# A change to a kernel

A Trainium2 kernel in raw Bass. Each change is traced through the code before it is run; then its result is given, and at the end why.

## The inputs

From the reference program:

~~~python
kernel_name = 'mk_hybrid_d2_jaxref_r8_12bae8'
~~~

The reference program's inputs, by name, type and shape:

~~~text
L0_attn_a_x: float32 [2, 512, 512]
L0_attn_a_w_q: float32 [512, 512]
L0_attn_a_w_k: float32 [512, 512]
L0_attn_a_w_v: float32 [512, 512]
L0_attn_a_w_o: float32 [512, 512]
L0_attn_b_W_in: float32 [2048, 512]
L0_attn_b_conv_w: float32 [1024, 4]
L0_attn_b_conv_b: float32 [1024]
L0_attn_b_W_x: float32 [64, 1024]
L0_attn_b_W_dt: float32 [1024, 32]
L0_attn_b_b_dt: float32 [1024]
L0_attn_b_A_log: float32 [1024, 16]
L0_attn_b_D: float32 [1024]
L0_attn_b_W_out: float32 [512, 1024]
L0_ffn_w_gate: float32 [1376, 512]
L0_ffn_b_gate: float32 [1376]
L0_ffn_w_up: float32 [1376, 512]
L0_ffn_b_up: float32 [1376]
L0_ffn_w_down: float32 [512, 1376]
L0_ffn_b_down: float32 [512]
L1_attn_a_wq: float32 [4096, 512]
L1_attn_a_wk: float32 [1024, 512]
L1_attn_a_wv: float32 [1024, 512]
L1_attn_a_wo: float32 [512, 4096]
L1_attn_b_w_gate: float32 [1376, 512]
L1_attn_b_w_up: float32 [1376, 512]
L1_attn_b_w_down: float32 [512, 1376]
L1_ffn_route_w: float32 [8, 512]
L1_ffn_A: float32 [8, 16, 512]
L1_ffn_Bw: float32 [8, 512, 16]
~~~

## The kernel

This version passes the check below. Parts that the changes do not touch are left out, as marked.

~~~python
from contextlib import ExitStack
import numpy as np
import concourse.bass as bass
from concourse import mybir
F32 = mybir.dt.float32
F32R = mybir.dt.float32r
I32 = mybir.dt.int32
BF16 = mybir.dt.bfloat16
ALU = mybir.AluOpType
ACT = mybir.ActivationFunctionType
AX = mybir.AxisListType
P = 128
B, L, H = 2, 512, 512
TT, HC = L // P, H // P
INTER = 1376
FK = -(-INTER // P)
D_IN, N_ST, R_DT, K_CONV = 1024, 16, 32, 4
DT = D_IN // P
A_HEADS, A_DK = 32, 16
G_KV, G_REP, G_HD = 8, 4, 128
GH = G_KV * G_REP
SYS, IMG = 35, 107
# ... lines 23 to 26 left out
TOPK = INTER // 2
TK_W = [512, 512, INTER - 1024]
LN_EPS, RMS_EPS = 1e-5, 1e-6
RING, RING_IN = 8, 4
# ... lines 31 to 43 left out
def schedule():
# ... lines 45 to 51 left out
    def mix(a, c):
        out, done = [], 0
        for n, item in enumerate(a):
# ... lines 55 to 57 left out
            done = want
# ... lines 59 to 70 left out
def item_units(item):
    kind = item[0]
    if kind == "attn_qkv":
        return [("aq", m) for m in range(HC)] + [("ak", m) for m in range(HC)] + [("av", c) for c in range(HC)]
    if kind == "attn_out":
        return [("ao", c) for c in range(HC)]
    if kind == "ffn":
        k = item[2]
        return ([("fg", k), ("fu", k)] if k < FK else []) + ([("fd", k - 1)] if k else [])
    if kind == "mfront":
        return [("mx", i) for i in range(DT)]
    if kind == "mback":
        i = item[2]
        return ([("mg", i)] if i < DT else []) + ([("mo", i - 1)] if i else [])
# ... lines 85 to 92 stand in the diff
                out += [("go", h - G_REP + r) for r in range(G_REP)]
        return out + [("go", GH - G_REP + r) for r in range(G_REP)]
    if kind == "topk":
        return [(w, j, c) for j in range(len(TK_W)) for w in ("tg", "tu") for c in range(HC)] + [("td", k) for k in range(FK)]
    return []
def columns(widths):
    at, out = 0, {}
    for name, w in widths:
        out[name] = (at, at + w)
        at += w
    return out, at
CONST, CONST_W = columns([("ident", P), ("mask", P), ("key_scale", P), ("cos", L), ("sin", L), ("rev", E)])
SMALL, SMALL_W = columns([("b_gate", FK), ("b_up", FK), ("conv_w", DT * K_CONV), ("conv_b", DT), ("b_dt", DT), ("D", DT),
                          ("A_log", DT * N_ST), ("W_x", DT * 64), ("W_dt", D_IN), ("route_A", HC * (E * R_LORA + E)), ("Bw", H)])
SEMS = """const_in small_in bdown_in x_in x_out unit_in_0 unit_in_1 unit_in_2 unit_in_3
unit_hi unit_split unit_used consts_ready eps_set negA_exp dve_step act_step x_added
ln_stat ln_sqrt ln_rows ln_turned ln_hi ln_lo
a_proj a_hi a_lo a_stack_out_0 a_stack_out_1 a_stack_in_0 a_stack_in_1 a_v a_v_kept a_scores a_shift a_exp
a_turned a_pT_act a_pT_dve a_values a_normed o_turned o_hi o_lo a_out
# ... lines 112 to 121 stand in the diff
    total, done = 0, {}
    for it in items:
        n = per.get(it[0], 0)
        if it[0] == "ffn" and it[2] == FK or it[0] == "mback" and it[2] == DT:
            n = TT
        total += n
        done[it[1]] = total if n else done.get(it[1], 0)
    return done
def hybrid_layers(nc, x_d, units_d, const_d, small_d, bdown_d, out_d):
    items = schedule()
    order = [u for it in items for u in item_units(it)]
    down_units = [u for u, name in enumerate(order) if name[0] in ("fd", "mo", "td")]
    row_done = added_by_row(items)
    first_unit, n = [], 0
    for it in items:
        first_unit.append(n)
        n += len(item_units(it))
    with ExitStack() as ctx:
# ... lines 140 to 163 left out
        f_g = sb("f_g", [P, 512])
        f_s = sb("f_s", [P, 512])
        f_hi = sb("f_hi", [P, 2, 512], F32R)
        f_lo = sb("f_lo", [P, 2, 512], F32R)
# ... lines 168 to 170 left out
        def cut(stage, words, parts=1, dt=F32):
            at = cuts.get(stage, 0)
            cuts[stage] = at + words
            base, size = areas["rows" if stage in ("n", "l") else "stages"]
            assert cuts[stage] <= size, (stage, cuts[stage])
            t = nc.alloc_sbuf_tensor_at(f"{stage}_{at}", [P, words * 4 // mybir.dt.size(dt)], dt, offset=base + 4 * at, align_bytes=4)
            return t[:, :] if parts == 1 else t[:, :].rearrange("p (a c) -> p a c", a=parts)
# ... lines 178 to 193 left out
        m_last = cut("m", DT * N_ST)
        m_pad = cut("m_front", 2 * 516, 2)
        m_acc = cut("m_front", 1024, 2)
        m_ssmT = cut("m", 512)
# ... lines 198 to 207 stand in the diff
        g_p = [g_pr[:, t * (t + 1) // 2 * P:(t + 1) * (t + 2) // 2 * P] for t in range(TT)]
        g_bank = [(0, 0), (0, P), (1, 0), (2, 0)]
        g_out_bank = [3, 7, 6, 3]
        g_pT = cut("g", TT * L, TT)
        g_a_hi, g_a_lo = cut("g", G_REP * L, G_REP, F32R), cut("g", G_REP * L, G_REP, F32R)
# ... lines 213 to 219 stand in the diff
        l_h = cut("l", TT * EW, TT)
        l_wh = cut("l", TT * P, TT)
        l_whT = cut("l", L)
        l_eq, l_rank, l_hot = cut("l", TT * E, TT), cut("l", TT * E, TT), cut("l", TT * E, TT)
        l_max, l_first = cut("l", TT), cut("l", TT)
        ps = ctx.enter_context(nc.psum_tensor("ps", [P, 8, 512], F32))
        def col(name, lo=0, hi=None):
            a, b = (CONST if name in CONST else SMALL)[name]
            t = const if name in CONST else small
            return t[:, a + lo:(a + hi if hi is not None else b)]
        def across(ap, n):
            return ap.unsqueeze(ap.ndim).broadcast_to(list(ap.shape) + [n])
        ident = col("ident")
        stack_d = nc.dram_tensor("stack_scratch", (B, 2, 4, A_HEADS, A_DK, L), F32, kind="Internal").ap()
        bc_d = nc.dram_tensor("bc_scratch", (B, 2 * N_ST, L), F32, kind="Internal").ap()
        def counting(eng, step=None):
            made, seen, uses = {}, {}, {}
            def did(ins, sem=None):
                sem = step if sem is None else sem
# ... lines 239 to 244 stand in the diff
            def reuse(name, sem, depth=1, step=1):
                uses[name] = uses.get(name, 0) + 1
                if uses[name] > depth:
                    eng.wait_ge(sem, step * (uses[name] - depth))
            def f_reuse():
                uses["f"] = uses.get("f", 0) + 1
                if uses["f"] > 2:
# ... lines 252 to 258 stand in the diff
            c = counting(sp)
            sp.dma_start(const[:, :], const_d).then_inc(s["const_in"], 16)
            for b in range(B):
                sp.dma_start(x[:, b], x_d[b].rearrange("(t p) h -> p t h", p=P)).then_inc(s["x_in"], 16)
            sp.dma_start(small[:, :], small_d).then_inc(s["small_in"], 16)
            sp.dma_start(bdown[:, :], bdown_d.partition_broadcast(P)).then_inc(s["bdown_in"], 16)
            at = {"u": 0, "bc": 0}
            def load_units(upto):
                while at["u"] < min(upto, len(order)):
                    u = at["u"]
# ... lines 269 to 271 left out
                    at["u"] += 1
# ... lines 273 to 276 left out
            for n, it in enumerate(items):
                nxt = first_unit[n] + len(item_units(it))
                b = it[1]
                if it[0] == "attn_qkv":
                    load_units(first_unit[n] + 2 * HC)
                    for qk in range(2):
                        for m in range(HC):
                            for part, sem, src in ((0, s["a_hi"], a_hi), (1, s["a_lo"], a_lo)):
                                c["need"](sem)
# ... lines 286 to 305 left out
                elif it[0] == "scan" and it[2:] == (1, 0, 0):
                    load_units(first_unit[n] + RING_IN)
# ... lines 308 to 312 left out
            for b in range(B):
                sp.wait_ge(s["x_added"], row_done[b])
                sp.dma_start(out_d[b].rearrange("(t p) h -> p t h", p=P), x[:, b]).then_inc(s["x_out"], 16)
            sp.wait_ge(s["x_out"], 16 * B)
# ... lines 317 to 323 stand in the diff
                    raw, r = w_in[:, u % RING_IN], u % RING
                    pool.wait_ge(unit_in[u % RING_IN], 16 * (u // RING_IN + 1))
                    if u >= RING:
                        pool.wait_ge(s["unit_used"], u - RING + 1)
                    c["did"](nc.gpsimd.tensor_scalar(w_hi[:, r], raw, 1.0, 1.0, ALU.mult, ALU.mult), s["unit_hi"])
                    c["did"](nc.gpsimd.tensor_tensor(w_lo[:, r], raw, w_hi[:, r].bitcast(F32), ALU.subtract), s["unit_split"])
                    at["u"] += 1
            for n, it in enumerate(items):
                if it[0] == "scan":
                    _, b, half, i, q = it
                    split_units(min(first_unit[n] + RING - 1, first_unit[n] + 4))
                    if q == 0:
                        c["need"](s["m_dtx"])
                        if i == 0:
                            pool.wait_ge(s["m_bc_in"], 16 * (2 * N_ST // 4) * (2 * b + half + 1))
                    for st in range(q * QS, (q + 1) * QS, 2):
                        c["reuse"]("m_u", s["m_h"], 2, 2)
# ... lines 341 to 346 stand in the diff
        def _(pe):
            c = counting(pe)
            need = c["need"]
            T = nc.tensor
            drains, drained = {}, {}
            at = {"u": 0, "owed": 0, "stacks": [0, 0]}
            def claim(bank, sem):
                if bank in drained:
                    pe.wait_ge(*drained[bank])
                drains[sem.name] = drains.get(sem.name, 0) + 1
                drained[bank] = (sem, drains[sem.name])
                return ps[:, bank]
            def mm(out, lhsT, rhs, start, stop, sem=None):
                ins = T.matmul(out, lhsT, rhs, start=start, stop=stop)
                if sem is not None:
                    ins.then_inc(sem, 1)
                elif at["owed"]:
                    ins.then_inc(s["unit_used"], at["owed"])
                    at["owed"] = 0
            def mm3(out, lhi, llo, rhi, rlo, start, stop, sem=None):
                mm(out, llo, rhi, start, False)
                mm(out, lhi, rlo, False, False)
                mm(out, lhi, rhi, False, stop, sem)
            def turn(out, in_, sem=None):
                ins = T.transpose(out, in_, ident)
                if sem is not None:
                    ins.then_inc(sem, 1)
# ... lines 374 to 381 left out
            def project(bank_ap, name, b, sem):
                hi, lo = unit(name)
                for k in range(HC):
                    w = slice(k * P, (k + 1) * P)
                    mm3(bank_ap, hi[:, w], lo[:, w], hT_hi[:, b, k], hT_lo[:, b, k], k == 0, k == HC - 1,
                        sem if k == HC - 1 else None)
                release()
            def rows(bank_ap, names, src_hi, src_lo, t, width, sem):
                for k in range(HC):
                    hi, lo = unit(names[k], k)
                    w = slice(t * P, (t + 1) * P)
                    mm3(bank_ap[:, 0:width], src_hi[:, k, w], src_lo[:, k, w], hi[:, 0:width], lo[:, 0:width],
                        k == 0, k == HC - 1, sem if k == HC - 1 else None)
            def turn_tiles(src, turned, drain):
                for k in range(HC):
                    o = claim(k, drain)
# ... lines 398 to 411 left out
            def attn_heads(b):
                steps = A_HEADS * TT
                for n in range(steps + A_VALUES):
                    if n < steps:
                        j, h, t = n // 8, n // 4 % 2, n % 4
                        if n % 8 == 0:
                            at["stacks"][j % 2] += 64
                            pe.wait_ge(stack_in[j % 2], at["stacks"][j % 2])
# ... lines 420 to 488 left out
            def mback(b, i):
                if i < DT:
                    project(claim(4 + i % 2, s["f_gated"]), ("mg", i), b, s["f_gate"])
# ... lines 492 to 494 left out
            def gqa(b):
                for half in range(2):
                    for t in range(TT):
                        rows(claim(t, s["g_v_kept"]), [("gv", half * HC + k) for k in range(HC)], hT_hi[:, b], hT_lo[:, b], t, 512, s["g_v"])
                    release(HC)
                project(claim(3, s["g_cos"]), ("gk", 0), b, s["g_k"])
                project(claim(7, s["g_cos"]), ("gq", 0), b, s["g_q"])
# ... lines 502 to 507 stand in the diff
                    drains["g_exp"] = drains.get("g_exp", 0) + 1
                    for t in range(TT):
                        bank, at_s = g_bank[t]
                        if t:
                            o = claim(bank, s["g_exp"]) if t > 1 else ps[:, bank]
                        else:
                            o = claim(bank, s["g_exp"])
                        w = (t + 1) * P
# ... lines 516 to 533 stand in the diff
                           kt == 0, kt == TT - 1, s["g_values"] if kt == TT - 1 else None)
                def out_rows(g, tiles):
                    if 0 in tiles:
                        need(s["g_lo"], G_REP)
                    for t in tiles:
                        o = claim(g_out_bank[t], s["x_added"])
                        for r in range(G_REP):
                            hi, lo = unit(("go", g * G_REP + r), r)
                            w = slice(t * P, (t + 1) * P)
                            mm3(o, g_a_hi[:, r, w], g_a_lo[:, r, w], hi, lo, r == 0, r == G_REP - 1,
                                s["g_out"] if r == G_REP - 1 else None)
                    if TT - 1 in tiles:
                        release(G_REP)
                scores(0)
# ... lines 548 to 555 stand in the diff
                        values(h - 1)
                    for t in range(TT):
                        turns(h, t)
                    if h + 1 < GH:
                        scores(h + 1)
                    if h % G_REP == 0 and h:
                        out_rows(h // G_REP - 1, range(TT - 1))
                values(GH - 1)
                out_rows(G_KV - 1, range(TT))
            def lora(b):
                for t in range(TT):
                    o = claim(4 + t // 2, s["l_read"]) if t % 2 == 0 else ps[:, 4 + t // 2]
                    a, w = t % 2 * EW, slice(t * P, (t + 1) * P)
                    for k in range(HC):
                        mm3(o[:, a:a + EW], hT_hi[:, b, k, w], hT_lo[:, b, k, w], ra_hi[:, k * EW:(k + 1) * EW],
# ... lines 571 to 578 left out
            def topk(b):
                for j, w in enumerate(TK_W):
                    for kind, sem, drain, bank in (("tg", s["k_gate"], s["k_silu"], 0), ("tu", s["k_up"], s["k_up_kept"], 4)):
                        for t in range(TT):
                            rows(claim(bank + t, drain), [(kind, j, k) for k in range(HC)], hT_hi[:, b], hT_lo[:, b], t, w, sem)
                        release(HC)
                need(s["k_masked"], TT)
                for k in range(FK + 1):
                    if k < FK:
                        kp = min(P, INTER - k * P)
                        o = claim(4 + k % 2, s["k_lo"])
                        for t in range(TT):
                            turn(o[0:kp, t * P:(t + 1) * P], k_s[:, t, k * P:k * P + kp], s["k_turned"] if t == TT - 1 else None)
                    if k:
                        down(("td", k - 1), k - 1, FK - 1, s["k_lo"], s["k_acc"], min(P, INTER - (k - 1) * P))
            stages = dict(ln=ln, attn_qkv=attn_qkv, attn_heads=attn_heads, attn_out=attn_out, ffn=ffn, mfront=mfront,
                          scan=scan, mback=mback, gqa=gqa, lora=lora, topk=topk)
            pe.wait_ge(s["const_in"], 16)
            pe.wait_ge(s["small_in"], 16)
            pe.wait_ge(s["consts_ready"], 1)
            for it in items:
                stages[it[0]](*it[1:])
# ... lines 601 to 609 stand in the diff
                for k in range(HC):
                    need(s["ln_turned"])
                    did(A(hT_hi[:, b, k], ps[:, k], ACT.Copy), s["ln_hi"])
            def attn_qkv(b):
                for m in range(2 * HC):
                    need(s["a_proj"])
                    reuse(f"a_hi{m % 2}", stack_out[m % 2], 1, 4 * 16)
                    did(A(a_hi[:, m % 2], ps[:, 4 + m % 2], ACT.Copy), s["a_hi"])
                for t in range(TT):
                    need(s["a_v"])
                    did(A(a_v[:, t], ps[:, t], ACT.Copy), s["a_v_kept"])
            def attn_heads(b):
                base = heads_done["a"]
                for n in range(A_HEADS * TT + A_TURN + 1):
                    if n < A_HEADS * TT:
# ... lines 625 to 628 left out
                        did(A(a_p[:, n % 4], ps[:, n % 4], ACT.Exp, bias=a_shift[:, n % 4:n % 4 + 1], scale=A_DK ** -0.5,
                              accum_out=a_sum[:, n % 16:n % 16 + 1]), s["a_exp"])
                    m = n - A_TURN - 1
                    if m >= 0 and m % 2:
                        act.wait_ge(s["a_turned"], base + m + 1)
                        if base + m >= 3:
                            act.wait_ge(s["a_values"], base + m - 2)
# ... lines 636 to 660 left out
            def scan(b, half, i, q):
                def time_step(i):
                    need(s["m_dt_pre"])
                    reuse("m_e", s["m_dt_sub"])
                    bias = col("b_dt", i, i + 1)
# ... lines 666 to 672 left out
                for st in range(q * QS, (q + 1) * QS):
                    reuse("m_dA", s["m_h"], 4)
                    did(A(m_dA[:, st % 4], m_dt[:, i % 2], ACT.Exp, scale=negA[:, i * N_ST + st:i * N_ST + st + 1]), s["m_dA"])
                if q == 0 and i + 1 < DT:
                    time_step(i + 1)
            def mback(b, i):
                if i < DT:
                    need(s["f_gate"])
                    reuse("f_g", s["f_mul"])
                    did(A(f_g[:, :], ps[:, 4 + i % 2], ACT.Silu), s["f_gated"])
            def gqa(b):
                for half in range(2):
                    for t in range(TT):
                        need(s["g_v"])
# ... lines 687 to 700 stand in the diff
                          scale=G_HD ** -0.5, accum_out=g_sum[:, t:t + 1]), s["g_exp"])
                def keep_turned(t):
                    act.wait_ge(s["g_turned"], heads_done["g"] * TT + t + 1)
                    if heads_done["g"]:
                        act.wait_ge(s["g_values"], heads_done["g"])
                    did(A(g_pT[:, 0:t + 1, t * P:(t + 1) * P], ps[:, 4 + t % 2, 0:(t + 1) * P].rearrange("p (a c) -> p a c", c=P),
                          ACT.Copy), s["g_pT_act"])
                def keep_values(h):
                    need(s["g_values"])
                    if h % G_REP == 0:
                        reuse("g_a_hi", s["g_out"], 1, TT)
                    did(A(g_a_hi[:, h % G_REP], ps[:, 6], ACT.Copy), s["g_hi"])
                swap(3, s["g_k"])
                swap(7, s["g_q"])
                swap(7, s["g_q"])
# ... lines 716 to 729 stand in the diff
                need(s["l_turned"])
                did(A(l_whT, ps[:, 6], ACT.Copy), s["l_kept"])
            def topk(b):
                lo = 0
                for w in TK_W:
                    for t in range(TT):
                        need(s["k_gate"])
# ... lines 737 to 742 stand in the diff
                    c["f_reuse"]()
                    did(A(f_hi[0:kp, k % 2], ps[0:kp, 4 + k % 2], ACT.Copy), s["k_hi"])
            stages = dict(ln=ln, attn_qkv=attn_qkv, attn_heads=attn_heads, attn_out=attn_out, ffn=ffn, mfront=mfront,
                          scan=scan, mback=mback, gqa=gqa, lora=lora, topk=topk)
            act.wait_ge(s["small_in"], 16)
            act.wait_ge(s["eps_set"], 2)
            did(A(negA[:, :], col("A_log"), ACT.Exp), s["negA_exp"])
            act.wait_ge(s["consts_ready"], 1)
            for it in items:
                if it[0] in ("ffn", "mback"):
                    if it[2] < (FK if it[0] == "ffn" else DT):
                        c["skip_f"]()
                stages[it[0]](*it[1:])
# ... lines 756 to 762 stand in the diff
                did(V.tensor_copy(hi, src))
                did(V.tensor_tensor(lo, src, hi.bitcast(F32), ALU.subtract), sem)
            def add_rows(b, t, bank):
                did(V.tensor_tensor(x[:, b, t], x[:, b, t], ps[:, bank], ALU.add), s["x_added"])
            def ln(b):
# ... lines 768 to 771 left out
                did(V.reciprocal(sd[:, :], sd[:, :]))
                for t in range(TT):
                    did(V.tensor_scalar(xn[:, t], x[:, b, t], mv[:, t, 0:1], sd[:, t:t + 1], ALU.subtract, ALU.mult), s["ln_rows"])
                for k in range(HC):
                    need(s["ln_hi"])
                    did(V.tensor_tensor(hT_lo[:, b, k], ps[:, k], hT_hi[:, b, k].bitcast(F32), ALU.subtract), s["ln_lo"])
# ... lines 778 to 782 left out
            def attn_heads(b):
                base = done["a"]
                steps = A_HEADS * TT
                for n in range(steps + A_VALUES + 1):
                    if n < steps:
                        r = slice(n % 4, n % 4 + 1)
                        need(s["a_scores"])
                        if n >= 4:
                            dve.wait_ge(s["a_exp"], base + n - 3)
# ... lines 792 to 794 left out
                    if 0 <= m < steps and m % 2 == 0:
                        dve.wait_ge(s["a_turned"], base + m + 1)
                        if base + m >= 3:
                            dve.wait_ge(s["a_values"], base + m - 2)
                        did(V.tensor_copy(a_pT[:, m % 3], ps[:, 4 + m % 2]), s["a_pT_dve"])
                    m = n - A_VALUES - 1
                    if m >= 0 and m % 8 == 7:
                        j = m // 8
                        dve.wait_ge(s["a_values"], base + m + 1)
# ... lines 804 to 857 left out
            def scan(b, half, i, q):
# ... lines 859 to 871 left out
                for st in range(q * QS, (q + 1) * QS, 2):
                    slot = st // 2 % 2 * 2
                    need(s["m_u"])
                    for r in range(2):
                        need(s["m_dA"])
                        at = i * N_ST + st + r
# ... lines 878 to 881 left out
                    if half == 0:
                        at = i * N_ST + st
                        did(V.tensor_copy(m_last[:, at:at + 2].unsqueeze(2), m_h[:, slot:slot + 2, HL - 1:HL]))
# ... lines 885 to 887 left out
                if q == N_ST // QS - 1:
                    y = m_xs[:, i, tokens]
                    did(V.scalar_tensor_tensor(y, y, col("D", i, i + 1), ps[:, 7, 0:HL], ALU.mult, ALU.add))
                    did(V.tensor_tensor(y, y, ps[:, 7, HL:L], ALU.add), s["m_y_kept"])
            def mback(b, i):
                if i < DT:
                    need(s["f_gated"])
                    did(V.tensor_tensor(f_s[:, :], m_xs[:, i], f_g[:, :], ALU.mult), s["f_mul"])
                    c["f_reuse"]()
                    split(f_hi[:, i % 2], f_lo[:, i % 2], f_s[:, :], s["f_split"])
# ... lines 898 to 934 stand in the diff
                        dve.wait_ge(s["g_values"], done["g"])
                    did(V.tensor_copy(g_pT[:, 0:t + 1, t * P:(t + 1) * P],
                                      ps[:, 4 + t % 2, 0:(t + 1) * P].rearrange("p (a c) -> p a c", c=P)), s["g_pT_dve"])
                def values_low(h):
                    need(s["g_hi"])
                    did(V.tensor_tensor(g_a_lo[:, h % G_REP], ps[:, 6], g_a_hi[:, h % G_REP].bitcast(F32), ALU.subtract), s["g_lo"])
# ... lines 941 to 973 stand in the diff
                values_low(GH - 1)
                for t in range(TT):
                    add(t)
            def lora(b):
# ... lines 978 to 981 left out
                did(V.reduce_max(l_max, logits, AX.X))
                did(V.tensor_tensor(l_eq, logits, across(l_max, E), ALU.is_equal))
                did(V.tensor_tensor(l_rank, l_eq, col("rev").unsqueeze(1).broadcast_to([P, TT, E]), ALU.mult))
                did(V.reduce_max(l_first, l_rank, AX.X))
                did(V.tensor_tensor(l_hot, l_rank, across(l_first, E), ALU.is_equal))
                did(V.tensor_tensor(l_hot, l_hot, across(l_max, E), ALU.mult))
                for t in range(TT):
                    did(V.tensor_tensor(l_wh[:, t].rearrange("p (e r) -> p e r", e=E), l_h[:, t, 0:er].rearrange("p (e r) -> p e r", e=E),
                                        across(l_hot[:, t], R_LORA), ALU.mult), s["l_wh"] if t == TT - 1 else None)
# ... lines 991 to 993 left out
            def topk(b):
                lo = 0
                for w in TK_W:
                    for t in range(TT):
                        need(s["k_up"])
                        did(V.tensor_copy(k_u[:, t, lo:lo + w], ps[:, 4 + t, 0:w]), s["k_up_kept"])
                    lo += w
# ... lines 1001 to 1024 stand in the diff
                    did(V.tensor_tensor_scan(k_s[:, t], k_eq, k_eq, 0.0, ALU.add, ALU.max))
                    did(V.scalar_tensor_tensor(k_eq, k_s[:, t], k_drop[:, t:t + 1], k_eq, ALU.is_gt, ALU.mult))
                    did(V.scalar_tensor_tensor(k_eq, k_abs[:, t], th, k_eq, ALU.is_gt, ALU.add))
                    did(V.tensor_tensor(k_s[:, t], k_u[:, t], k_eq, ALU.mult), s["k_masked"])
                for k in range(FK):
                    kp = min(P, INTER - k * P)
                    need(s["k_hi"])
                    c["f_reuse"]()
                    did(V.tensor_tensor(f_lo[0:kp, k % 2], ps[0:kp, 4 + k % 2], f_hi[0:kp, k % 2].bitcast(F32), ALU.subtract), s["k_lo"])
                add_accumulators(b, s["k_acc"])
            stages = dict(ln=ln, attn_qkv=attn_qkv, attn_heads=attn_heads, attn_out=attn_out, ffn=ffn, mfront=mfront,
                          scan=scan, mback=mback, gqa=gqa, lora=lora, topk=topk)
            did(V.memset(eps[:, 0:1], LN_EPS), s["eps_set"])
            did(V.memset(eps[:, 1:2], RMS_EPS), s["eps_set"])
            dve.wait_ge(s["const_in"], 16)
# ... lines 1040 to 1043 left out
            did(V.tensor_copy(mask_r[:, :], col("mask")))
# ... lines 1045 to 1049 left out
def unit_block(name, w):
# ... lines 1051 to 1060 left out
    if kind in ("aq", "ak", "fg", "fu", "mx", "gq", "gk"):
        src = w[dict(aq="L0_attn_a_w_q", ak="L0_attn_a_w_k", fg="L0_ffn_w_gate", fu="L0_ffn_w_up", mx="L0_attn_b_W_in",
                     gq="L1_attn_a_wq", gk="L1_attn_a_wk")[kind]]
# ... lines 1064 to 1066 left out
    if kind in ("av", "ao", "fd", "mo", "go", "td"):
        src = w[dict(av="L0_attn_a_w_v", ao="L0_attn_a_w_o", fd="L0_ffn_w_down", mo="L0_attn_b_W_out", go="L1_attn_a_wo",
# ... lines 1069 to 1073 left out
    src = w["L1_attn_b_w_gate" if kind == "tg" else "L1_attn_b_w_up"]
# ... lines 1075 to 1130 left out
~~~

## The check

Each version is built for the chip and then run in the instruction-level simulator with its race detector on. The run must end, and the outputs must be finite and agree with the reference within bounds. A version can fail by a data race, a semaphore race, a deadlock, NaN or inf, wrong values, a read of memory that it has not written, or a refusal by the build. The simulator fills memory that was never written with NaN and refuses most reads of bytes that still belong to an earlier tile.

## Change 1, to the kernel above

~~~diff
--- before.py
+++ after.py
@@ -85,8 +85,8 @@
     if kind == "gqa":
         out = [("gv", i) for i in range(2 * HC)] + [("gk", 0), ("gq", 0), ("gq", 1)]
         for h in range(GH):
-            if (h + 1) % G_REP == 0 and h + 1 < GH:
-                out.append(("gk", (h + 1) // G_REP))
+            if (h + 2) % G_REP == 0 and h + 2 < GH:
+                out.append(("gk", (h + 2) // G_REP))
             if h + 2 < GH:
                 out.append(("gq", h + 2))
             if h % G_REP == 0 and h:
@@ -112,10 +112,10 @@
 f_gate f_up f_gated f_mul f_split f_acc
 m_proj m_pad_zero m_pad m_conv m_silu m_ssm m_ssm_kept m_rms_in m_rms_sqrt m_rows m_turned m_rows_kept m_bc_out m_bc_in
 m_dt_pre m_dt_exp m_dt_ln m_dt_clip m_dt_sub m_dtx m_dA m_u m_h m_hc m_y m_y_kept
-g_v g_v_kept g_k g_q g_swap g_cos g_rot g_k_split g_q_split g_scores g_shift g_exp g_p g_turned g_pT_act g_pT_dve
+g_v g_v_kept g_k g_q g_swap g_cos g_rot g_roped g_q_high g_k_split g_q_split g_scores g_shift g_exp g_p g_turned g_pT_act g_pT_dve
 g_values g_hi g_lo g_out
 l_h l_read l_wh l_turned l_kept l_out
-k_bits k_gate k_up k_silu k_up_kept k_abs k_masked k_turned k_hi k_lo k_acc
+k_bits k_cand k_count k_gate k_up k_silu k_up_kept k_abs k_masked k_turned k_hi k_lo k_acc
 """.split()
 def added_by_row(items):
     per = dict(attn_out=TT, gqa=TT * G_KV, lora=TT, topk=TT)
@@ -198,10 +198,10 @@
         m_ssm, m_sq = cut("m_front", TT * 64, TT), cut("m_front", TT * 64, TT)
         m_rms = cut("m_front", 3 * TT)
         g_v = cut("g", TT * 1024, TT)
-        g_sw, g_qk = cut("g", 1024, 2), cut("g", 512)
-        g_t1, g_t2 = f_g[:, :], f_s[:, :]
-        g_k0_hi, g_k0_lo = cut("g", P, 1, F32R), cut("g", P, 1, F32R)
-        g_k_hi, g_k_lo = cut("g", 512, 1, F32R), cut("g", 512, 1, F32R)
+        g_sw, g_qk, g_kk = cut("g", 1024, 2), cut("g", 1024, 2), cut("g", 512)
+        g_t1 = f_g[:, :]
+        g_k0_hi, g_k0_lo = cut("g", 2 * P, 2, F32R), cut("g", 2 * P, 2, F32R)
+        g_k_hi, g_k_lo = f_hi, f_lo
         g_q_hi, g_q_lo = cut("g", 1024, 2, F32R), cut("g", 1024, 2, F32R)
         g_s0 = cut("g", P)
         g_pr = cut("g", TT * (TT + 1) // 2 * P)
@@ -213,7 +213,9 @@
         g_max, g_sh, g_sum, g_inv = cut("g", TT), cut("g", TT), cut("g", TT), cut("g", TT)
         k_s, k_u, k_abs = cut("k", TT * INTER, TT), cut("k", TT * INTER, TT), cut("k", TT * INTER, TT)
         k_eq = cut("k", INTER)
-        k_junk = cut("k", INTER // 2, 1, BF16)
+        k_junk = cut("k", INTER, 2, BF16)
+        k_sign = k_eq[:, :].bitcast(BF16)
+        k_sum, k_low, k_high = cut("k", 2), cut("k", 1, 1, I32), cut("k", 1, 1, I32)
         k_cnt, k_drop = cut("k", TT), cut("k", TT)
         k_t, k_cand, k_ok = cut("k", TT, 1, I32), cut("k", TT, 1, I32), cut("k", TT, 1, I32)
         k_bit = cut("k", 1, 1, I32)
@@ -239,6 +241,10 @@
                 ins.then_inc(sem, 1)
                 made[sem.name] = made.get(sem.name, 0) + 1
                 eng.wait_ge(sem, made[sem.name])
+            def go(ins, sem=None):
+                sem = step if sem is None else sem
+                ins.then_inc(sem, 1)
+                made[sem.name] = made.get(sem.name, 0) + 1
             def need(sem, k=1):
                 seen[sem.name] = seen.get(sem.name, 0) + k
                 eng.wait_ge(sem, seen[sem.name])
@@ -252,7 +258,7 @@
                     eng.wait_ge(s["unit_used"], down_units[uses["f"] - 3] + 1)
             def skip_f():
                 uses["f"] = uses.get("f", 0) + 1
-            return dict(did=did, need=need, reuse=reuse, f_reuse=f_reuse, skip_f=skip_f)
+            return dict(did=did, go=go, need=need, reuse=reuse, f_reuse=f_reuse, skip_f=skip_f)
         block = ctx.enter_context(nc.Block())
         @block.sync
         def _(sp):
@@ -317,7 +323,9 @@
         @block.gpsimd
         def _(pool):
             c = counting(pool)
-            at = {"u": 0}
+            need = c["need"]
+            at, ropes = {"u": 0}, {"all": 0, "q": 0}
+            pool.wait_ge(s["const_in"], 16)
             def split_units(upto):
                 while at["u"] < min(upto, len(order)):
                     u = at["u"]
@@ -341,6 +349,22 @@
                         slot = st // 2 % 2 * 2
                         c["did"](nc.gpsimd.tensor_tensor(m_u[:, slot:slot + 2], m_dtx[:, i % 2].unsqueeze(1).broadcast_to([P, 2, HL]),
                                                       m_bc[:, st:st + 2], ALU.mult), s["m_u"])
+                elif it[0] == "gqa":
+                    names = item_units(it)
+                    for k, name in enumerate(names):
+                        if name[0] not in ("gk", "gq"):
+                            continue
+                        split_units(first_unit[n] + min(k + RING - 1, len(names)))
+                        need(s["g_swap"], 2)
+                        sw = g_sw[:, ropes["all"] % 2]
+                        c["did"](nc.gpsimd.tensor_tensor(sw, sw, col("sin"), ALU.mult), s["g_rot"])
+                        ropes["all"] += 1
+                        if name[0] == "gq":
+                            need(s["g_q_high"])
+                            r = ropes["q"] % 2
+                            c["did"](nc.gpsimd.tensor_tensor(g_q_lo[:, r], g_qk[:, r], g_q_hi[:, r].bitcast(F32), ALU.subtract), s["g_q_split"])
+                            ropes["q"] += 1
+                    split_units(first_unit[n] + len(names))
                 else:
                     split_units(first_unit[n] + len(item_units(it)))
         @block.tensor
@@ -502,6 +526,7 @@
                 project(claim(7, s["g_cos"]), ("gq", 1), b, s["g_q"])
                 need(s["g_v_kept"], 2 * TT)
                 def scores(h):
+                    g = h // G_REP % 2
                     need(s["g_q_split"])
                     if h % G_REP == 0:
                         need(s["g_k_split"])
@@ -516,18 +541,18 @@
                         o = o[:, at_s:at_s + w]
                         q_hi, q_lo = g_q_hi[:, h % 2, t * P:w], g_q_lo[:, h % 2, t * P:w]
                         if t == 0:
-                            mm3(o, q_hi, q_lo, g_k0_hi, g_k0_lo, True, True)
+                            mm3(o, q_hi, q_lo, g_k0_hi[:, g], g_k0_lo[:, g], True, True)
                         else:
-                            mm3(o, q_hi, q_lo, g_k_hi[:, 0:w], g_k_lo[:, 0:w], True, False)
+                            mm3(o, q_hi, q_lo, g_k_hi[:, g, 0:w], g_k_lo[:, g, 0:w], True, False)
                             mm(o[:, t * P:w], ident_r[:, :], mask_r[:, :], False, True, s["g_scores"])
                 def turns(h, t):
                     need(s["g_p"])
-                    o = claim(4 + t % 2, s["g_pT_act"] if t % 2 else s["g_pT_dve"])
+                    o = claim(4 + t % 2, s["g_pT_act"] if t else s["g_pT_dve"])
                     for kt in range(t + 1):
                         turn(o[:, kt * P:(kt + 1) * P], g_p[t][:, kt * P:(kt + 1) * P], s["g_turned"] if kt == t else None)
                 def values(h):
-                    need(s["g_pT_act"], 2)
-                    need(s["g_pT_dve"], 2)
+                    need(s["g_pT_act"], TT - 1)
+                    need(s["g_pT_dve"])
                     o = claim(6, s["g_lo"])
                     for kt in range(TT):
                         mm(o[:, kt * P:], g_v[:, kt, h // G_REP * P:(h // G_REP + 1) * P], g_pT[:, kt, kt * P:],
@@ -548,8 +573,8 @@
                 for h in range(GH):
                     if h % G_REP == 1 and h > 1:
                         out_rows(h // G_REP - 1, [TT - 1])
-                    if (h + 1) % G_REP == 0 and h + 1 < GH:
-                        project(claim(3, s["g_cos"]), ("gk", (h + 1) // G_REP), b, s["g_k"])
+                    if (h + 2) % G_REP == 0 and h + 2 < GH:
+                        project(claim(3, s["g_cos"]), ("gk", (h + 2) // G_REP), b, s["g_k"])
                     if h + 2 < GH:
                         project(claim(7, s["g_cos"]), ("gq", h + 2), b, s["g_q"])
                     if h:
@@ -601,9 +626,9 @@
         @block.scalar
         def _(act):
             c = counting(act, s["act_step"])
-            did, need, reuse = c["did"], c["need"], c["reuse"]
+            did, go, need, reuse = c["did"], c["go"], c["need"], c["reuse"]
             A = nc.scalar.activation
-            heads_done = {"a": 0, "g": 0, "swap": 0}
+            heads_done = {"a": 0, "g": 0, "swap": 0, "counts": 0}
             def ln(b):
                 need(s["ln_stat"])
                 did(A(sd[:, :], mv[:, :, 1], ACT.Sqrt, bias=eps[:, 0:1]), s["ln_sqrt"])
@@ -687,14 +712,15 @@
                         did(A(g_v[:, t, half * 512:(half + 1) * 512], ps[:, t], ACT.Copy), s["g_v_kept"])
                 def swap(bank, sem):
                     need(sem)
-                    reuse("g_sw", s["g_rot"], 2)
+                    reuse("g_sw", s["g_roped"], 2)
                     sw = g_sw[:, heads_done["swap"] % 2]
                     heads_done["swap"] += 1
                     did(A(sw[0:64, :], ps[64:128, bank], ACT.Copy), s["g_swap"])
                     did(A(sw[64:128, :], ps[0:64, bank], ACT.Copy), s["g_swap"])
                 def exp(t):
                     bank, at_s = g_bank[t]
-                    need(s["g_shift"])
+                    if t % 2 == 0:
+                        need(s["g_shift"])
                     if heads_done["g"]:
                         act.wait_ge(s["g_turned"], heads_done["g"] * TT)
                     did(A(g_p[t], g_s0 if t == 0 else ps[:, bank, at_s:at_s + (t + 1) * P], ACT.Exp, bias=g_sh[:, t:t + 1],
@@ -716,14 +742,14 @@
                 for h in range(GH):
                     for t in range(TT):
                         exp(t)
-                    if (h + 1) % G_REP == 0 and h + 1 < GH:
+                    if (h + 2) % G_REP == 0 and h + 2 < GH:
                         swap(3, s["g_k"])
                     if h + 2 < GH:
                         swap(7, s["g_q"])
                     if h:
                         keep_values(h - 1)
-                    keep_turned(1)
-                    keep_turned(3)
+                    for t in range(1, TT):
+                        keep_turned(t)
                     heads_done["g"] += 1
                 keep_values(GH - 1)
             def lora(b):
@@ -737,6 +763,14 @@
                         did(A(k_s[:, t, lo:lo + w], ps[:, t, 0:w], ACT.Silu), s["k_silu"])
                         did(A(k_abs[:, t, lo:lo + w], k_s[:, t, lo:lo + w], ACT.Abs), s["k_abs"])
                     lo += w
+                first = heads_done["counts"]
+                with act.Fori(0, 31) as bit:
+                    act.wait_ge(s["k_cand"], bit + (first // 2 + 1))
+                    for r in range(2):
+                        A(k_sign[:, r * INTER:(r + 1) * INTER], k_abs[:, 2 + r], ACT.Sign, bias=k_cand.bitcast(F32)[:, 2 + r:3 + r], scale=-1.0,
+                          accum_out=k_sum[:, r:r + 1]).then_inc(s["k_count"], 1)
+                        act.wait_ge(s["k_count"], bit * 2 + (first + r + 1))
+                heads_done["counts"] += 62
                 for k in range(FK):
                     kp = min(P, INTER - k * P)
                     need(s["k_turned"])
@@ -756,7 +790,7 @@
         @block.vector
         def _(dve):
             c = counting(dve, s["dve_step"])
-            did, need, reuse = c["did"], c["need"], c["reuse"]
+            did, go, need, reuse = c["did"], c["go"], c["need"], c["reuse"]
             V = nc.vector
             done = {"a": 0, "g": 0, "bits": 0, "swap": 0}
             def split(hi, lo, src, sem):
@@ -898,37 +932,36 @@
                 else:
                     add_accumulators(b, s["f_acc"])
             def gqa(b):
-                def rope(bank):
-                    need(s["g_swap"], 2)
+                def rope(out, bank):
                     did(V.tensor_tensor(g_t1, ps[:, bank], col("cos"), ALU.mult), s["g_cos"])
-                    did(V.tensor_tensor(g_t2, g_sw[:, done["swap"] % 2], col("sin"), ALU.mult), s["g_rot"])
+                    need(s["g_rot"])
+                    did(V.tensor_tensor(out, g_t1, g_sw[:, done["swap"] % 2], ALU.add), s["g_roped"])
                     done["swap"] += 1
-                    did(V.tensor_tensor(g_qk, g_t1, g_t2, ALU.add))
-                def rope_k():
-                    rope(3)
-                    split(g_k0_hi, g_k0_lo, g_qk[:, 0:P], None)
-                    did(V.tensor_scalar(g_qk[:, 0:SYS], g_qk[:, 0:SYS], 0.5, None, ALU.mult))
-                    did(V.tensor_scalar(g_qk[:, SYS:IMG], g_qk[:, SYS:IMG], 1.5, None, ALU.mult))
-                    split(g_k_hi, g_k_lo, g_qk, s["g_k_split"])
+                def rope_k(g):
+                    need(s["g_k"])
+                    rope(g_kk, 3)
+                    k0, g = g_kk[:, 0:P], g % 2
+                    did(V.tensor_copy(g_k0_hi[:, g], k0))
+                    did(V.tensor_tensor(g_k0_lo[:, g], k0, g_k0_hi[:, g].bitcast(F32), ALU.subtract))
+                    go(V.tensor_scalar(g_kk[:, 0:SYS], g_kk[:, 0:SYS], 0.5, None, ALU.mult))
+                    did(V.tensor_scalar(g_kk[:, SYS:IMG], g_kk[:, SYS:IMG], 1.5, None, ALU.mult))
+                    split(g_k_hi[:, g], g_k_lo[:, g], g_kk, s["g_k_split"])
                 def rope_q(h):
-                    rope(7)
-                    split(g_q_hi[:, h % 2], g_q_lo[:, h % 2], g_qk, s["g_q_split"])
-                def shift(t):
-                    if t != 1:
-                        need(s["g_scores"])
+                    need(s["g_q"])
+                    reuse("g_qk", s["g_q_split"], 2)
+                    rope(g_qk[:, h % 2], 7)
+                    did(V.tensor_copy(g_q_hi[:, h % 2], g_qk[:, h % 2]), s["g_q_high"])
+                def top(t, src=None):
                     bank, at_s = g_bank[t]
-                    src = ps[:, bank, at_s:at_s + (t + 1) * P]
-                    if t == 0:
-                        did(V.tensor_tensor(g_s0, src, col("key_scale"), ALU.mult))
-                        did(V.tensor_tensor(g_s0, g_s0, col("mask"), ALU.add))
-                        src = g_s0
-                    did(V.reduce_max(g_max[:, t:t + 1], src, AX.X))
-                    did(V.tensor_scalar(g_sh[:, t:t + 1], g_max[:, t:t + 1], -G_HD ** -0.5, None, ALU.mult), s["g_shift"])
-                def norm(t):
-                    need(s["g_exp"])
-                    p = g_p[t]
-                    did(V.reciprocal(g_inv[:, t:t + 1], g_sum[:, t:t + 1]))
-                    did(V.tensor_scalar(p, p, g_inv[:, t:t + 1], None, ALU.mult), s["g_p"])
+                    return V.reduce_max(g_max[:, t:t + 1], ps[:, bank, at_s:at_s + (t + 1) * P] if src is None else src, AX.X)
+                def shifts(t):
+                    pair = slice(t, t + 2)
+                    did(V.tensor_scalar(g_sh[:, pair], g_max[:, pair], -G_HD ** -0.5, None, ALU.mult), s["g_shift"])
+                def norms(t):
+                    need(s["g_exp"], 2)
+                    did(V.reciprocal(g_inv[:, t:t + 2], g_sum[:, t:t + 2]))
+                    go(V.tensor_scalar(g_p[t], g_p[t], g_inv[:, t:t + 1], None, ALU.mult), s["g_p"])
+                    go(V.tensor_scalar(g_p[t + 1], g_p[t + 1], g_inv[:, t + 1:t + 2], None, ALU.mult), s["g_p"])
                 def keep_turned(t):
                     dve.wait_ge(s["g_turned"], done["g"] * TT + t + 1)
                     if done["g"]:
@@ -941,33 +974,36 @@
                 def add(t):
                     need(s["g_out"])
                     add_rows(b, t, g_out_bank[t])
-                rope_k()
+                rope_k(0)
                 rope_q(0)
                 rope_q(1)
                 for h in range(GH):
                     adds = h % G_REP == 1 and h > 1
-                    shift(0)
-                    shift(1)
+                    need(s["g_scores"])
+                    go(top(1))
+                    did(V.tensor_tensor(g_s0, ps[:, 0, 0:P], col("key_scale"), ALU.mult))
+                    did(V.tensor_tensor(g_s0, g_s0, col("mask"), ALU.add))
+                    did(top(0, g_s0))
+                    shifts(0)
                     if adds:
                         add(0)
-                    shift(2)
-                    norm(0)
+                    need(s["g_scores"])
+                    go(top(2))
+                    need(s["g_scores"])
+                    did(top(3))
+                    shifts(2)
+                    norms(0)
                     if adds:
                         add(1)
-                    shift(3)
-                    norm(1)
+                    norms(2)
                     if adds:
                         add(2)
-                    norm(2)
-                    norm(3)
-                    if adds:
                         add(3)
-                    if (h + 1) % G_REP == 0 and h + 1 < GH:
-                        rope_k()
                     if h:
                         values_low(h - 1)
                     keep_turned(0)
-                    keep_turned(2)
+                    if (h + 2) % G_REP == 0 and h + 2 < GH:
+                        rope_k((h + 2) // G_REP)
                     if h + 2 < GH:
                         rope_q(h + 2)
                     done["g"] += 1
@@ -1001,24 +1037,40 @@
                 need(s["k_abs"], TT * len(TK_W))
                 did(V.memset(k_t, 0))
                 did(V.memset(k_bit, 1 << 30))
-                base = done["bits"]
-                per = TT + 4
+                base, base_count = done["bits"], done["bits"] // 4
+                per = 8
                 with dve.Fori(0, 31) as bit:
                     def step(ins, k):
                         ins.then_inc(s["k_bits"], 1)
                         dve.wait_ge(s["k_bits"], bit * per + (base + k + 1))
-                    step(V.tensor_scalar(k_cand, k_t, k_bit, None, ALU.bitwise_or), 0)
-                    for t in range(TT):
-                        step(V.tensor_scalar(k_junk, k_abs[:, t], k_cand.bitcast(F32)[:, t:t + 1], None, ALU.is_lt, ALU.add,
+                    V.tensor_scalar(k_cand[:, 2:4], k_t[:, 2:4], k_bit, None, ALU.bitwise_or).then_inc(s["k_cand"], 1)
+                    step(V.tensor_scalar(k_cand[:, 0:2], k_t[:, 0:2], k_bit, None, ALU.bitwise_or), 0)
+                    for t in range(2):
+                        step(V.tensor_scalar(k_junk[:, t], k_abs[:, t], k_cand.bitcast(F32)[:, t:t + 1], None, ALU.is_lt, ALU.add,
                                              accum_out=k_cnt[:, t:t + 1]), 1 + t)
-                    step(V.tensor_scalar(k_ok, k_cnt, TOPK - 0.5, -1.0, ALU.is_lt, ALU.mult), TT + 1)
-                    step(V.scalar_tensor_tensor(k_t, k_ok, k_bit, k_t, ALU.bitwise_and, ALU.bitwise_or), TT + 2)
-                    step(V.tensor_scalar(k_bit, k_bit, 1, None, ALU.logical_shift_right), TT + 3)
+                    step(V.tensor_scalar(k_ok[:, 0:2], k_cnt[:, 0:2], TOPK - 0.5, -1.0, ALU.is_lt, ALU.mult), 3)
+                    step(V.scalar_tensor_tensor(k_t[:, 0:2], k_ok[:, 0:2], k_bit, k_t[:, 0:2], ALU.bitwise_and, ALU.bitwise_or), 4)
+                    dve.wait_ge(s["k_count"], bit * 2 + (base_count + 2))
+                    step(V.tensor_scalar(k_ok[:, 2:4], k_sum, 2.0 * TOPK - INTER - 0.5, -1.0, ALU.is_lt, ALU.mult), 5)
+                    step(V.scalar_tensor_tensor(k_t[:, 2:4], k_ok[:, 2:4], k_bit, k_t[:, 2:4], ALU.bitwise_and, ALU.bitwise_or), 6)
+                    step(V.tensor_scalar(k_bit, k_bit, 1, None, ALU.logical_shift_right), 7)
                 done["bits"] += 31 * per
                 thr = k_t.bitcast(F32)
+                for t in range(2, TT):
+                    th, up = thr[:, t:t + 1], k_ok[:, t:t + 1]
+                    did(V.tensor_scalar(k_junk[:, 0], k_abs[:, t], th, None, ALU.is_le, ALU.add, accum_out=k_cnt[:, t:t + 1]))
+                    did(V.tensor_scalar(up, k_cnt[:, t:t + 1], TOPK - 0.5, None, ALU.is_lt))
+                    did(V.tensor_scalar(k_low, k_t[:, t:t + 1], 0xFFFF, None, ALU.bitwise_and))
+                    did(V.tensor_scalar(k_high, k_t[:, t:t + 1], 16, None, ALU.logical_shift_right))
+                    did(V.tensor_tensor(k_low, k_low, up, ALU.add))
+                    did(V.tensor_scalar(up, k_low, 16, None, ALU.logical_shift_right))
+                    did(V.tensor_tensor(k_high, k_high, up, ALU.add))
+                    did(V.tensor_scalar(k_low, k_low, 0xFFFF, None, ALU.bitwise_and))
+                    did(V.tensor_scalar(k_high, k_high, 16, None, ALU.logical_shift_left))
+                    did(V.tensor_tensor(k_t[:, t:t + 1], k_high, k_low, ALU.bitwise_or))
                 for t in range(TT):
                     th = thr[:, t:t + 1]
-                    did(V.tensor_scalar(k_junk, k_abs[:, t], th, None, ALU.is_lt, ALU.add, accum_out=k_cnt[:, t:t + 1]))
+                    did(V.tensor_scalar(k_junk[:, 0], k_abs[:, t], th, None, ALU.is_lt, ALU.add, accum_out=k_cnt[:, t:t + 1]))
                     did(V.tensor_scalar(k_drop[:, t:t + 1], k_cnt[:, t:t + 1], -1.0, TOPK + 0.5, ALU.mult, ALU.add))
                     did(V.tensor_scalar(k_eq, k_abs[:, t], th, None, ALU.is_equal))
                     did(V.tensor_tensor(k_u[:, t], k_u[:, t], k_s[:, t], ALU.mult))
~~~

### Trace

1. The diff in order.
- `item_units`: the `gk` unit of a group moves one head earlier, to `(h + 2) % G_REP == 0`.
- `SEMS`: adds `g_roped`, `g_q_high`, `k_cand`, `k_count`.
- Buffers: `g_qk` becomes two slots, `g_kk` is new, `g_t2` goes, `g_k0_*` gets two slots, and `g_k_hi/lo` alias `f_hi/f_lo`. `k_junk` gets two slots; `k_sign` is a bf16 view of `k_eq`; `k_sum`, `k_low`, `k_high` are new.
- `counting`: `go` increments without waiting.
- GpSimd: multiplies `g_sw` by `sin` and forms `g_q_lo`.
- TensorE: key slot `g`, the `g_pT_act`/`g_pT_dve` counts, and the earlier `gk` projection into bank 3.
- ScalarE: `swap` reuse by `g_roped`, paired `g_shift`, three `keep_turned`, a 31-trip counting loop.
- VectorE: `rope` reordered, paired shifts and norms, earlier `rope_k`, and the split threshold search.

2. Unit order. Names emit `gk (h+2)//4` before `gq h+2`; PE projects in the same order at h = 2, 6, ..., 26 and 30 is excluded by `h + 2 < GH`. ACT swaps 3 then 7, and DVE runs `rope_k` then `rope_q`. All four sequences agree.

3. Can GpSimd starve PE of units? Before rope k it splits below k+7, so its last ring wait asks for k-1 used units. For gq7 the preceding four names are `go` units of group 0. Their release rides on the first matmul of the gq7 project, whose own unit was already split at gq6 (k-5, limit k+2). PE therefore reaches that matmul and the wait can be met.

4. Key slots. At h=2 `rope_k(1)` writes slot 1 while `scores(3)` reads slot 0. At h=6 slot 0 is rewritten; DVE waited on all `g_scores` of heads 0 to 3 earlier. Aliasing `f_hi` gives shape [P,2,512], so `g_k_hi[:, g, 0:w]` fits. `need(s["g_k"])` follows earlier down matmuls, because MATMULs complete in program order per the Trainium skill's TensorE page.

5. Query slots. For h+2, `reuse("g_qk", s["g_q_split"], 2)` waits until GpSimd has finished the split of head h in that slot, covering `g_qk` and its read of `g_q_hi`. PE's reads by `scores(h)` precede the last `g_scores` that DVE took at head h. `g_q_lo` is rewritten only after `g_q_high`, so it inherits that order.

6. `g_sw`. ACT writes two halves, GpSimd needs `g_swap` 2 and raises `g_rot`, DVE adds and raises `g_roped`. ACT's reuse depth 2 on `g_roped` protects the slot. The operands are in SBUF, so GpSimd is legal there, and `const_in` is awaited at its start.

7. Banks 3 and 7: who reads them? ACT's `swap` does `need(sem)` and then two copies from `ps[64:128, bank]` and `ps[0:64, bank]`. DVE reads `ps[:, bank]` by `cos` and raises `g_cos`. After a `claim(7, s["g_cos"])`, PE's next claim of bank 7 waits on that semaphore alone before overwriting. In the old code `need(s["g_swap"], 2)` stood before the `cos` product, so `g_cos` also implied that both ACT copies were finished. The new `rope` does the product directly after `need(s["g_q"])`, and the wait it does have, `need(s["g_rot"])`, comes after `g_cos` was raised.

8. First trips by number. PE projects gk0 into bank 3 (drain `g_cos`=1), gq0 into bank 7 (drain 2), then gq1 must claim bank 7 and waits `g_cos` >= 2. DVE: `rope_k(0)` raises 1, then waits `g_rot` 1, which covers only the bank 3 swap. `rope_q(0)` takes `g_q` 1 and raises `g_cos` 2. ACT's bank 7 swap for q0 follows the bank 3 swap and waits only for `g_q` 1. Nothing links its two copies to `g_cos` 2.

9. Could another wait restore the order? GpSimd needs `g_swap` 4 for `g_rot` 2, but gq1's split lies within the limit k+7 = 15 set at the first rope, before that. `need(s["g_v_kept"], 2 * TT)` comes after gq1 and names ACT work older than the swaps. `reuse("g_qk", ...)` is inactive for the first two uses. So PE's gq1 matmul may write bank 7 while ACT reads q0 there.

10. Middle trip. At head h PE claims bank 7 for gq(h+2) on the `g_cos` of q(h+1), except at h = 5, 9, ..., 29, where that claim waits on `x_added`. The `values(h-1)` waits on `g_pT_act`, which would prove that ACT passed the swap of head h-1, come after this project. The omission persists. Besides that, in the first trips of step 8 ACT's swap and DVE's product both start on `g_q` and read the same bank in the same quadrants; the Trainium skill's PSUM page says that even read against read there collides.

11. `go` in the softmax: `go(top(1))` raises `dve_step`, and later `did` waits cover its count before `shifts(0)`. `go(top(2))` is covered by `did(top(3))`. In `norms`, each `g_p` increment rides on its own multiply. `g_shift` is one per pair and `exp` takes it at t = 0 and 2. `g_pT_act` is 3 and `g_pT_dve` 1 per head, matching `TT - 1` and 1.

12. The topk loop: ACT waits `k_cand` >= bit+1, raises `k_count` 2 per trip, and DVE waits 2*bit+2. The second row has `first`=62, half is 31, and DVE's 31*8//4 = 62 agrees. `k_sign` uses 2*INTER bf16 in INTER words, so it fits. `k_cand[2:4]` is rewritten only after `k_count`.

13. Weighing: unit order, slots, counts and the threshold loop close. The wait moved past the `cos` product leaves bank 3 and 7 reads by ACT unordered with DVE's read and, more firmly, with PE's next write. The first gqa meets it. It ends no engine's progress, so the forecast is a reported race rather than a hang.

Verdict before the run: it fails with a data race (chance of passing: 6 in 100).

### Result

The version failed with a data race.

~~~text
PsumBankConflict: PSUM bank conflict (core 0): Activation READ(ps) and the earlier DVE READ(ps) both use PSUM bank 3, partitions 64-95, and nothing orders them: the earlier instruction is DVE instruction #2359 and engine Activation is only synchronized with DVE instructions through #2358.
Prior Instruction I-33267 : DVE TensorTensor wait:S[g_k]>=1 out=[dt.float32@f_g_set:[[512, 128], [1, 512]]] in=[dt.float32@ps_set+1536:[[4096, 128], [1, 512]], dt.float32@const_sb_set+384:[[1416, 128], [1, 512]]] op=AluOpType.mult  update:S[g_cos]++1
Current Instruction I-23564 : ACT Activation wait:S[g_k]>=1 out=[dt.float32@g_4096_83_set:[[1024, 64], [1, 512]]] in=[dt.float32@ps_set+263680:[[4096, 64], [1, 512]], 0, 1, 0] func=ActivationFunctionType.Copy  update:S[g_swap]++1
Prior Instruction Traceback:
  File
~~~

## Trying a fix

Trace steps 7, 8 and 10 found it: ACT's `g_swap` copy and DVE's `g_cos` product #2359 each wait only for `g_k` >= 1, and both read bank 3. A wait for two `g_swap` counts before the product orders them and restores PE's `g_cos` guarantee.

~~~diff
--- before.py
+++ after.py
@@ -934,4 +934,5 @@
             def gqa(b):
                 def rope(out, bank):
+                    need(s["g_swap"], 2)
                     did(V.tensor_tensor(g_t1, ps[:, bank], col("cos"), ALU.mult), s["g_cos"])
                     need(s["g_rot"])
~~~

`rope` serves both `rope_k` and `rope_q`, so one line orders banks 3 and 7: both ACT copies, then DVE's product, then PE's claim on `g_cos`. ACT raises `g_swap` twice per rope in the same order. Its slot wait names the rope two earlier, which needs no later swap, so no cycle appears. The risk is a hidden second fault, chiefly the unwaited `go` pair in `norms` or the new threshold loop. Chance of passing: 84 in 100.

The patched version passed the check.

The run confirms that the one added wait removes the reported conflict and that no second fault shows in the simulator; the patched version was not run on a chip. It cures the fault in both ropes: `g_cos` again follows both ACT copies, so the first PE claims are covered too. It gives up only the overlap of ACT's copies with DVE's product. `need(s["g_k"])` and `need(s["g_q"])` are now redundant but harmless.

## Why change 1 failed

The deciding rule is in the Trainium skill's PSUM page: two engines on one bank and quadrant collide, reads against reads included. Before the change, `need(s["g_swap"], 2)` stood ahead of the `cos` product and kept the order PE, ACT, DVE. On trn2 that page reports error 1004 and mostly wrong data for colliding readers, so a chip would give both when the reads overlap (not run).

The trace in hindsight. Step 7 found the moved wait; step 10's last sentence named the reported kind of pair, DVE read against ACT read.

Step 10's "The omission persists" is false for PE's write at every head after head 0: `turns(h-1, 3)` claims bank 5 and waits for ACT's `keep_turned(1)` of head h-1, which follows `swap(7, s["g_q"])` of q(h+1).

Step 13's "more firmly, with PE's next write" is wrong: the readers meet first, and bank 3's next write, gk1 at h=2, is covered by the same claim in `turns(1, 3)`.

Two PE writes were unordered in each `gqa` call of the failing version: gq1 over q0, as in steps 8 and 9, and gq2 over q1 at head 0, where no `turns` of that call has yet run. The message reports neither; the patched version orders both through `g_cos`. Its pass supports steps 11 and 12 in the simulator.

To carry over. When a wait on one reader's semaphore is moved or replaced in a kernel where two engines read one PSUM bank in the same quadrant, check that the two reads are still ordered, and that the next writer's waits, taken together, still imply that both reads are done.
